# A change to a kernel

A Trainium2 kernel in raw Bass. Each change is traced through the code before it is run; then its result is given, and at the end why.

## The inputs

From the reference program:

~~~python
kernel_name = 'mk_vit_tower_d2_tok_img1024_r4_d8ce14'
~~~

The reference program's inputs, by name, type and shape:

~~~text
x: float32 [16, 3, 96, 96]
L0_tok_W_lin: float32 [256, 768]
L0_tok_b_lin: float32 [256]
L0_tok_class_token: float32 [1, 1, 256]
L0_tok_position_embeddings: float32 [1, 37, 256]
L0_attn_w_q: float32 [256, 1024]
L0_attn_w_k: float32 [256, 1024]
L0_attn_w_v: float32 [256, 1024]
L0_attn_w_o: float32 [1024, 256]
L0_attn_rel_bias_table: float32 [32, 16]
L0_ffn_router_w: float32 [7, 256]
L0_ffn_w_gate: float32 [7, 256, 1024]
L0_ffn_w_up: float32 [7, 256, 1024]
L0_ffn_w_down: float32 [7, 1024, 256]
L0_ffn_sw_gate: float32 [1, 256, 1024]
L0_ffn_sw_up: float32 [1, 256, 1024]
L0_ffn_sw_down: float32 [1, 1024, 256]
L1_attn_W_delta: float32 [256, 256]
L1_attn_b_delta: float32 [256]
L1_attn_W_value: float32 [256, 256]
L1_attn_b_value: float32 [256]
L1_ffn_W_r: float32 [256, 256]
L1_ffn_W_k: float32 [256, 256]
L1_ffn_W_v: float32 [256, 256]
L1_ffn_mu_r: float32 [256]
L1_ffn_mu_k: float32 [256]
~~~

## The kernel

This version passes the check below. Parts that the changes do not touch are left out, as marked.

~~~python
import math
from contextlib import ExitStack
import numpy as np
import concourse.bass as bass
from concourse import mybir
F32 = mybir.dt.float32
F32R = mybir.dt.float32r
ACT = mybir.ActivationFunctionType
ALU = mybir.AluOpType
AX = mybir.AxisListType
P = 128
B = 16
# ... lines 13 to 16 left out
N = B * T
D = 256
KD = D // P
# ... lines 20 to 23 left out
INNER = HEADS * DH
HP = INNER // P
HID = 1024
KH = HID // P
E = 7
NX = E + 1
C = 2
NC = N // C
# ... lines 32 to 36 left out
TT = NT // P
# ... lines 38 to 40 left out
SLOTS = 256
ST = SLOTS // P
W1 = KD * HID
# ... lines 44 to 59 left out
def pat(a, off, *dims):
    return bass.AP(a.tensor, a.offset + off, [list(a.ap[0])] + [list(d) for d in dims])
def vit_tower(nc, patches, w_lin, par, const, table, w_q, w_k, w_v, w_o, w_gate, w_up, w_down, w_l1, rconst, out):
    ctx = ExitStack()
    with ctx:
        def sb(name, cols, dt=F32):
            return ctx.enter_context(nc.sbuf_tensor(name, [P, cols], dt))
        def sem(name):
            return ctx.enter_context(nc.semaphore(name))
        ws = sb("w_stage", 3 * W1)
        vreg = sb("v_region", PAIRS * INNER)
        hT = sb("hT", KD * N)
        xnf = sb("xn_f32", KD * NT)
        xc = sb("x_centred", KD * N)
# ... lines 74 to 78 left out
        sreg = sb("s_region", 3072)
# ... lines 80 to 85 left out
        ones = sb("ones_over_d", P)
        zero = sb("zeros", P)
        small = sb("small", 24)
        wh = sb("w_hi", 3 * W1, F32R)
        wl = sb("w_lo", 3 * W1, F32R)
# ... lines 91 to 93 left out
        ps = ctx.enter_context(nc.psum_tensor("ps", [P, 8, 512], F32))
# ... lines 95 to 108 left out
        G = KD * SLOTS
# ... lines 110 to 133 left out
        row_f, tok_w = vreg[:, r1 + 41:r1 + 56], vreg[:, r1 + 56:r1 + 66]
        L1AT = (HID // 2, HID + HID // 2, W1 + HID // 2, W1 + HID + HID // 2)
        def last_part(i):
            if i < 4:
                return wh[:, L1AT[i]:L1AT[i] + KD * D], wl[:, L1AT[i]:L1AT[i] + KD * D]
            x_h, x_l = xg(NX)
            return x_h[:, 0:KD * D], x_l[:, 0:KD * D]
# ... lines 141 to 147 stand in the diff
        XT = [(0, 4, 7, 0), (4, 8, 7, 0), (8, 10, 6, 0)]
        assert XT[-1][1] == TT * KD
        LG0, POS0, CNT0 = 0, 48, 96
        count_i = ctx.enter_context(nc.sbuf_tensor("count_i", [P, 1], mybir.dt.int32))
        row_i = ctx.enter_context(nc.sbuf_tensor("row_i", [P, 3 * TT], mybir.dt.uint32))
        s = {n: sem(n) for n in (
            "d_par d_const d_table d_l1 d_out "
            "const_set pad_set mask_set bias_mm bias_ev d_bias tok_hi tok_lo tok_mm cls_set h_ready "
# ... lines 156 to 166 stand in the diff
        d_w = [sem(f"d_w{i}") for i in range(3)]
        w_hi = [sem(f"w_hi{i}") for i in range(3)]
        w_lo = [sem(f"w_lo{i}") for i in range(3)]
        HALVES = ("g0", "u0", "g1", "u1")
        PARTS = HALVES + ("dn",)
        d_e = {n: sem(f"d_{n}") for n in PARTS}
        hi_e = {n: sem(f"hi_{n}") for n in PARTS}
        lo_e = {n: sem(f"lo_{n}") for n in PARTS}
# ... lines 175 to 177 left out
        def bank(k, cols=512, off=0):
            return ps[:, k, off:off + cols]
        def chunk(a, c, width=N):
            return pat(a, c * NC, [width, KD], [1, NC])
        def piece(a, n, rows=KH):
            if n == "dn":
                return a[:, 2 * W1:2 * W1 + rows * D]
            return pat(a[:], (n[0] == "u") * W1 + int(n[1]) * (HID // 2), [HID, KD], [1, HID // 2])
# ... lines 186 to 189 left out
        def v_bank(pair, n):
            return 2 * (pair % 2) + n if pair < PPC else 2 + n
        def qk_bank(n):
            return 4 if n == 1 else 6
        def var_bank(L, c):
            return 6 - 2 * c if L == 1 else 4 + 2 * c
        block = ctx.enter_context(nc.Block())
        @block.sync
        def _(sp):
            for i in range(3):
                for o, x, n in ((wlin_s, w_lin, KF * D // 3), (patch_s, patches, PW // 3)):
# ... lines 201 to 212 left out
            sp.dma_start(part(2).rearrange("p (k n) -> p k n", k=HP), rows(w_o, HP)).then_inc(d_w[2], 16)
# ... lines 214 to 216 left out
                sp.dma_start(pat(bias[b2 * T:(b2 + 1) * T, :], b2 * T, [T2, HEADS], [1, T]),
                             bias_q[0:T, :].rearrange("p (h k) -> p h k", h=HEADS)).then_inc(s["d_bias"], 16)
# ... lines 219 to 227 stand in the diff
                    sp.dma_start(piece(ws, n, rows).rearrange("p (k n) -> p k n", k=rows),
                                 w_down[x].rearrange("(k p) n -> p k n", p=P)[:, 0:rows, :]).then_inc(d_e[n], 16)
                else:
                    w, j = (w_gate if n[0] == "g" else w_up), int(n[1])
                    sp.dma_start(piece(ws, n),
                                 w[x].rearrange("(k p) n -> p k n", p=P)[:, :, j * (HID // 2):(j + 1) * (HID // 2)]
                                 ).then_inc(d_e[n], 16)
            def reload(n, e, rows=KH):
                sp.wait_ge(lo_e[n], e)
# ... lines 237 to 246 stand in the diff
            for n in HALVES:
                reload(n, 1)
            reload("dn", 1)
            sp.wait_ge(s["d_rows"], 16 * 2 * TT)
            sp.dma_start(x_rows[:, 0:G].rearrange("p (s n) -> p s n", s=ST),
                         xrows[0:SLOTS, :].rearrange("(s p) n -> p s n", p=P)).then_inc(s["d_x1"], 16)
            sp.dma_start(x_rows[:, G:E * G].rearrange("p (s n) -> p s n", n=D),
                         xrows[SLOTS:E * SLOTS, :].rearrange("(s p) n -> p s n", p=P)).then_inc(s["d_x2"], 16)
# ... lines 255 to 266 left out
            for c in range(C):
# ... lines 268 to 271 left out
                sp.dma_start(out.rearrange("(m p) n -> p m n", p=P)[:, :, c * NC:(c + 1) * NC],
                             chunk(tmp[5], c)).then_inc(s["d_out"], 16)
            sp.wait_ge(s["d_out"], 16 * C)
        @block.gpsimd
        def _(pool):
            g = nc.gpsimd
            g.memset(ones[:], 1.0 / D).then_inc(s["const_set"], 1)
            g.memset(zero[:], 0.0).then_inc(s["const_set"], 1)
# ... lines 280 to 283 left out
            def half_low(n, e):
                pool.wait_ge(hi_e[n], e + 1)
                g.tensor_tensor(piece(wl, n), piece(ws, n), piece(wh, n).bitcast(F32),
                                ALU.subtract).then_inc(lo_e[n], 1)
            def down_low(e, rows=KH):
                pool.wait_ge(hi_e["dn"], e + 1)
                g.tensor_tensor(piece(wl, "dn", rows), piece(ws, "dn", rows), piece(wh, "dn", rows).bitcast(F32),
                                ALU.subtract).then_inc(lo_e["dn"], 1)
            r = slice(W1 + W1 // 2, 2 * W1)
            pool.wait_ge(w_hi[1], 1)
            g.tensor_tensor(wl[:, r], ws[:, r], wh[:, r].bitcast(F32), ALU.subtract).then_inc(s["up_lo"], 1)
            for t in range(2 * HP + 1):
                if t < 2 * HP:
                    pool.wait_ge(s["maxed"], t + 1)
                    sc = pat(sreg[0:T2, :], (t % 3) * SC, [T2, 8], [1, T2])
                    g.tensor_tensor(sc, sc, pat(stat[0:T2, :], (t % 3) * 24, [1, 8], [0, T2]),
                                    ALU.subtract).then_inc(s["shifted"], 1)
                if t >= 1:
                    u = t - 1
                    pool.wait_ge(s["recip"], u + 1)
# ... lines 304 to 312 stand in the diff
                n = tokens(t)
                for k in range(2):
                    g.indirect_dma_start(xrows, bass.IndirectOffsetOnAxis(ap=row_i[0:n, k * TT + t:k * TT + t + 1], axis=0),
                                         xt_f[0:n, t * D:(t + 1) * D], None).then_inc(s["d_rows"], 16)
            half_low("u0", 1)
            half_low("u1", 1)
            down_low(1)
            pool.wait_ge(s["count_set"], 1)
            with pool.If(pool.value_load(count_i[0:1, 0:1]) <= SLOTS):
                for e in range(1, E):
                    half_low("u0", e + 1)
                    half_low("u1", e + 1)
                    down_low(e + 1)
                def fetch(t):
                    n = tokens(t)
                    for k, o in ((0, back0), (1, back1)):
# ... lines 329 to 335 stand in the diff
                    fetch(t)
                half_low("u0", NX)
                fetch(TT - 1)
                down_low(NX, KH // 2)
# ... lines 340 to 345 left out
            with pool.Else():
                def dense_expert(e):
                    def weigh(u):
                        pool.wait_ge(s["gate_mul"], e * 16 + (u + 1 - BACK))
# ... lines 350 to 353 left out
                    def low(u):
                        pool.wait_ge(s["hid_hi"], e * 16 + (u + 1 - BACK))
                        g.tensor_tensor(hid_l[:, (u % 4) * NC:(u % 4 + 1) * NC],
                                        wprod_b[:, (u % 2) * NC:(u % 2 + 1) * NC],
                                        hid_h[:, (u % 4) * NC:(u % 4 + 1) * NC].bitcast(F32),
                                        ALU.subtract).then_inc(s["hid_lo"], 1)
# ... lines 360 to 387 left out
        def _(act):
            a = nc.scalar
            def log_exp_tables():
                a.preload_act_table_set("natural_log_exp_and_others")
# ... lines 392 to 400 left out
            def preload(func, j):
                a.activation(small[:, 8 + j:9 + j], eps[:, 0:1], func)
            def square(L, c):
                act.wait_ge(s["ln_xc"], 2 * L + c + 1)
                a.activation(chunk(sq[:], c), chunk(xc[:], c), ACT.Square).then_inc(s["ln_sq"], 1)
            def root(L, c):
                r = rstd[:, c * NC:(c + 1) * NC]
                act.wait_ge(s["ln_var"], 2 * L + c + 1)
                a.activation(r, bank(var_bank(L, c), NC), ACT.Ln, bias=eps[:, 0:1]).then_inc(s["ln_log"], 1)
                act.wait_ge(s["ln_log"], 2 * L + c + 1)
                a.activation(r, r, ACT.Exp, scale=-0.5).then_inc(s["ln_rs"], 1)
            def high(L, c):
                act.wait_ge(s["ln_xn"], 2 * L + c + 1)
                a.activation(chunk(xh[:], c, NT), chunk(xnf[:], c, NT), ACT.Copy).then_inc(s["ln_hi"], 1)
# ... lines 415 to 452 left out
            for t in range(2 * HP + 2):
                if t >= 2:
# ... lines 455 to 458 left out
                    a.activation(pat(ptb[0:T2, :], (v % 2) * SC, [SC // 2, 2], [1, SC // 2]),
                                 pat(ps[0:T2, 2, :], 0, [512, 2], [1, SC // 2]), ACT.Copy).then_inc(s["pt_ev"], 1)
# ... lines 461 to 469 left out
                if t < 2 * HP:
                    act.wait_ge(s["shifted"], t + 1)
                    sc = sreg[0:T2, (t % 3) * SC:(t % 3 + 1) * SC]
                    a.activation(sc, sc, ACT.Exp).then_inc(s["expd"], 1)
                if t >= 2:
                    act.wait_ge(s["ctx_mm"], v + 1)
                    hp, c = v // 2, v % 2
                    a.activation(ctx_h[:, hp * N + c * NC:hp * N + (c + 1) * NC], bank(4 + v % 2, NC),
                                 ACT.Copy).then_inc(s["ctx_hi"], 1)
            act.dma_start(rcb, rconst).then_inc(s["d_rc"], 16)
# ... lines 480 to 497 stand in the diff
                if not (isinstance(e, int) and e == 0 and u < 2):
                    act.wait_ge(s["gate_mul"], done + (u - 1))
                a.activation(silu_b[:, (u % 2) * NC:(u % 2 + 1) * NC], bank(2 * (u % 2), NC),
                             ACT.Silu).then_inc(s["silu_ok"], 1)
            def shared_high(u):
                act.wait_ge(s["gate_mul"], u + 1)
                if u >= 4:
                    act.wait_ge(s["dn_mm"], u - 3)
                a.activation(hid_h[:, (u % 4) * NC:(u % 4 + 1) * NC], prod_b[:, (u % 2) * NC:(u % 2 + 1) * NC],
                             ACT.Copy).then_inc(s["hid_hi"], 1)
            def tokens_copy(i):
                n0, n1, b, o = XT[i]
                act.wait_ge(s["xt_mm"], i + 1)
                a.activation(xt_f[:, n0 * P:n1 * P], bank(b, (n1 - n0) * P, o), ACT.Copy).then_inc(s["xt_ok"], 1)
# ... lines 512 to 528 stand in the diff
                a.activation(xg(e)[0], src, ACT.Copy).then_inc(s["g_xh"], 1)
            rows_high(1)
            act.wait_ge(s["gu_mm"], FRONT)
            piece_high("g1", 1)
            piece_high("u1", 1)
            act.wait_ge(s["dn_mm"], FRONT)
            piece_high("dn", 1)
            def last_high():
                act.wait_ge(s["d_l1"], 16)
                for i in range(5):
                    r = slice(i * KD * D, (i + 1) * KD * D)
                    a.activation(last_part(i)[0], l1_s[:, r], ACT.Copy).then_inc(s["l1_hi"], 1)
            def back_silu(i):
                act.wait_ge(s["b_mm"], i + 1)
                a.activation(silu_k[:, (i % 2) * NC:(i % 2 + 1) * NC], bank(2 * (i % 2), NC),
                             ACT.Silu).then_inc(s["b_silu"], 1)
            def back_high(i):
                act.wait_ge(s["b_mul"], i + 1)
                a.activation(bh_h[:, i * NC:(i + 1) * NC], prod_k[:, (i % 2) * NC:(i % 2 + 1) * NC],
                             ACT.Copy).then_inc(s["b_hi"], 1)
            def scale_second(t):
                n = tokens(t)
                act.wait_ge(d_back[t], 32)
                a.activation(back1[0:n, t * D:(t + 1) * D], back1[0:n, t * D:(t + 1) * D], ACT.Copy,
                             scale=tok_w[0:n, TT + t:TT + t + 1]).then_inc(s["r_scaled"], 1)
# ... lines 554 to 562 left out
            def dense_expert(e):
                def high(u):
                    act.wait_ge(s["weighted"], e * 16 + (u - 13))
                    act.wait_ge(s["dn_mm"], e * 16 + (u - 3 - BACK))
                    a.activation(hid_h[:, (u % 4) * NC:(u % 4 + 1) * NC], wprod_b[:, (u % 2) * NC:(u % 2 + 1) * NC],
                                 ACT.Copy).then_inc(s["hid_hi"], 1)
# ... lines 569 to 574 left out
            with act.If(act.value_load(count_i[0:1, 0:1]) <= SLOTS):
                def gathered_expert(e):
# ... lines 577 to 581 left out
                    def high(i):
                        act.wait_ge(s["g_mul"], x * 4 + (i + 1))
                        a.activation(gh_h[:, i * G:(i + 1) * G], prod_g[:, (i % 2) * G:(i % 2 + 1) * G],
                                     ACT.Copy).then_inc(s["g_hi"], 1)
# ... lines 586 to 606 left out
                    o = (e % 2) * G
                    a.activation(y_s[:, o:o + D], bank(4, D), ACT.Copy).then_inc(s["y_ok"], 1)
                    act.wait_ge(s["y_ok"], 2 * e)
                    y0 = YLAST if final else x * SLOTS
# ... lines 611 to 616 stand in the diff
                for e in range(1, NX):
                    gathered_expert(e)
                back((3, 4))
            with act.Else():
                def all_high(e):
                    act.wait_ge(s["gate_mul"], e * 16 - BACK)
                    for n in HALVES:
# ... lines 624 to 629 stand in the diff
                    dense_expert(e)
                act.wait_ge(s["gate_mul"], NX * 16 - BACK)
                piece_high("g0", NX)
                piece_high("u0", NX)
                act.wait_ge(s["dn_mm"], NX * 16 - BACK)
                piece_high("dn", NX, KH // 2)
# ... lines 636 to 643 left out
            def previous(c):
                act.wait_ge(s["ln_xn"], 8 + 2 * c)
                for k in (1, 0):
                    for m in range(KD):
                        j = 2 * k + m
                        a.activation(pat(tmp[(4, 1)[k]], m * N + c * NC, [T, BC], [1, T]),
                                     pat(xnf[:], m * XW + c * BC * (T + 1), [T + 1, BC], [1, T]),
                                     ACT.Copy, scale=small[:, 4 + j:5 + j]).then_inc(s["mix_mul"], 1)
            def mix_high(c):
                for k in (1, 0):
                    act.wait_ge(s["mix_ok"], 4 * c + 4 - 2 * k)
                    a.activation(chunk((xh[:, 0:KD * N], xk_h)[k], c), chunk(tmp[2 + k], c),
                                 ACT.Copy).then_inc(s["mix_hi"], 1)
# ... lines 657 to 679 left out
        def _(dve):
            v = nc.vector
            chain = [0]
            def link(ins):
                chain[0] += 1
                ins.then_inc(s["dve_chain"], 1)
                dve.wait_ge(s["dve_chain"], chain[0])
            def sub(o, x, hi):
                return v.tensor_tensor(o, x, hi.bitcast(F32), ALU.subtract)
            def w_low(p, n):
                return sub(wl[:, p * W1:p * W1 + n], ws[:, p * W1:p * W1 + n],
                           wh[:, p * W1:p * W1 + n]).then_inc(w_lo[p], 1)
            for i in range(3):
                for j, (o, x, h, n) in enumerate(((wl, wlin_s, wh, KF * D // 3), (patch_l, patch_s, patch_h, PW // 3))):
                    r = slice(i * n, (i + 1) * n)
                    dve.wait_ge(s["tok_hi"], 2 * i + j + 1)
                    sub(o[:, r], x[:, r], h[:, r]).then_inc(s["tok_lo"], 1)
# ... lines 697 to 703 left out
            for i, (m, c) in enumerate(MC):
                dve.wait_ge(s["tok_mm"], i + 1)
                v.scalar_tensor_tensor(out=pat(hT[:], m * N + c * NC + 1, [T, BC], [1, NP]),
                                       in0=bank(4 + i, NPC).rearrange("p (b n) -> p b n", b=BC),
                                       scalar=pb[:, PB_BLIN + m:PB_BLIN + m + 1],
                                       in1=pat(pb[:], PB_POS + m * T + 1, [0, BC], [1, NP]),
                                       op0=ALU.add, op1=ALU.add).then_inc(s["h_ready"], 1)
            def centre(L, c):
                dve.wait_ge(s["ln_mean"], 2 * L + c + 1)
                v.tensor_tensor(chunk(xc[:], c), chunk(hT[:], c), pat(bank(2 * c), 0, [0, KD], [1, NC]),
                                ALU.subtract).then_inc(s["ln_xc"], 1)
            def normal(L, c):
                dve.wait_ge(s["ln_rs"], 2 * L + c + 1)
                v.tensor_tensor(chunk(xnf[:], c, NT), chunk(xc[:], c), pat(rstd[:], c * NC, [0, KD], [1, NC]),
                                ALU.mult).then_inc(s["ln_xn"], 1)
            def low(L, c):
                dve.wait_ge(s["ln_hi"], 2 * L + c + 1)
                sub(chunk(xl[:], c, NT), chunk(xnf[:], c, NT), chunk(xh[:], c, NT)).then_inc(s["ln_lo"], 1)
            def norm(L):
                centre(L, 0)
# ... lines 724 to 744 left out
            for t in range(2 * HP + 3):
                if t < 2 * HP:
# ... lines 747 to 751 left out
                    v.tensor_tensor(pat(sc, 0, [PPC * T2, 2], [T2, PPC], [1, T2]),
                                    pat(ps[0:T2, 0, :], 0, [512, 2], [T2, PPC], [1, T2]),
                                    pat(bias[0:T2, :], 2 * hp * T2, [T2, 2], [0, PPC], [1, T2]),
                                    ALU.add).then_inc(s["sc_ev"], 1)
                    dve.wait_ge(s["sc_ev"], t + 1)
                    v.tensor_reduce(stat[0:T2, (t % 3) * 24:(t % 3) * 24 + 8], sc.rearrange("p (g k) -> p g k", g=8),
                                    AX.X, ALU.max).then_inc(s["maxed"], 1)
# ... lines 759 to 761 left out
                if 1 <= t <= 2 * HP:
# ... lines 763 to 765 left out
                    v.tensor_reduce(sm, pat(sreg[0:T2, :], (u % 3) * SC, [T2, 8], [1, T2]),
                                    AX.X, ALU.add).then_inc(s["summed"], 1)
# ... lines 768 to 772 left out
                if t >= 3:
# ... lines 774 to 777 left out
                    sub(ctx_l[:, r], bank(4 + u % 2, NC), ctx_h[:, r]).then_inc(s["ctx_lo"], 1)
            def piece_low(n, e):
                dve.wait_ge(hi_e[n], e + 1)
                sub(piece(wl, n), piece(ws, n), piece(wh, n)).then_inc(lo_e[n], 1)
            def add_attention(i):
                m, c = MC[i]
# ... lines 784 to 809 stand in the diff
                    dve.wait_ge(s["dn_mm"], u - 3)
                r = slice((u % 4) * NC, (u % 4 + 1) * NC)
                sub(hid_l[:, r], prod_b[:, (u % 2) * NC:(u % 2 + 1) * NC], hid_h[:, r]).then_inc(s["hid_lo"], 1)
# ... lines 813 to 815 left out
            def rank_experts():
# ... lines 817 to 825 left out
                v.tensor_tensor(pat(sel_r, 0, [8, TT], [1, E]), pat(selm, 0, [E, TT], [1, E]),
                                pat(rcb, RB_REAL, [1, TT], [0, E]), ALU.mult).then_inc(s["sel_set"], 1)
            def shift_logits():
                link(v.tensor_reduce(mx5, pat(lg, 0, [8, TT], [1, E]), AX.X, ALU.max))
                v.tensor_tensor(pat(ex, 0, [E, TT], [1, E]), pat(lg, 0, [8, TT], [1, E]),
                                pat(mx5, 0, [1, TT], [0, E]), ALU.subtract).then_inc(s["rt_shift"], 1)
            def token_weights():
                dve.wait_ge(s["rt_exp"], 1)
                link(v.tensor_tensor(ex, ex, selm, ALU.mult))
                link(v.tensor_reduce(sm5, pat(ex, 0, [E, TT], [1, E]), AX.X, ALU.add))
                link(v.reciprocal(sm5, sm5))
                v.memset(pat(comb, E, [8, TT]), 1.0).then_inc(s["comb_set"], 1)
                v.tensor_tensor(pat(comb, 0, [8, TT], [1, E]), pat(ex, 0, [E, TT], [1, E]),
                                pat(sm5, 0, [1, TT], [0, E]), ALU.mult).then_inc(s["comb_set"], 1)
            def rows():
                dve.wait_ge(s["pos_mm"], 1)
# ... lines 842 to 848 left out
                v.tensor_scalar(pat(rowb, E - 1, [E, TT]), pat(rowb, E - 1, [E, TT]),
                                float(SLOTS - ZROW), None, ALU.add)
                link(v.tensor_reduce(row_f[:, 0:2 * TT], pat(pick, 0, [E, 2 * TT], [1, E]), AX.X, ALU.add))
                v.tensor_copy(row_i[:, 0:2 * TT], row_f[:, 0:2 * TT]).then_inc(s["rows_set"], 1)
                v.tensor_copy(count_i[:], count).then_inc(s["count_set"], 1)
            def late_rows():
# ... lines 855 to 868 stand in the diff
                v.tensor_tensor(hT[:, r], hT[:, r], bank(4 + i, NC), ALU.add).then_inc(done, 1)
            dve.wait_ge(s["d_const"], 16)
            for u in range(FRONT):
                r = slice((u % 2) * NC, (u % 2 + 1) * NC)
                dve.wait_ge(s["silu_ok"], u + 1)
                if u >= 2:
                    dve.wait_ge(s["hid_hi"], u - 1)
                    dve.wait_ge(s["hid_lo"], u - 1)
# ... lines 877 to 895 stand in the diff
                if u == 10:
                    dve.wait_ge(s["dn_mm"], KH)
                    add_shared(0, s["acc_ok"])
                    add_shared(1, s["acc_ok"])
            shared_low(FRONT - 1)
            def rows_low(e):
# ... lines 902 to 904 left out
                sub(pat(x_l, 0, [SLOTS, KD], [1, SLOTS]), pat(src, 0, [SLOTS, KD], [1, SLOTS]) if e == 1 else src,
                    pat(x_h, 0, [SLOTS, KD], [1, SLOTS])).then_inc(s["g_xl"], 1)
# ... lines 907 to 919 left out
            def weigh(t):
# ... lines 921 to 923 left out
                v.scalar_tensor_tensor(out=back0[0:n, o:o + D], in0=back0[0:n, o:o + D],
                                       scalar=tok_w[0:n, t:t + 1], in1=back1[0:n, o:o + D],
                                       op0=ALU.mult, op1=ALU.add).then_inc(s["mixed"], 1)
# ... lines 927 to 935 left out
            def last_low(i):
                dve.wait_ge(s["l1_hi"], i + 1)
                sub(last_part(i)[1], l1_s[:, i * KD * D:(i + 1) * KD * D], last_part(i)[0]).then_inc(s["l1_lo"], 1)
            def dense_expert(e):
                for u in range(16):
                    dve.wait_ge(s["silu_ok"], e * 16 + (u + 1 - BACK))
                    dve.wait_ge(s["weighted"], e * 16 + (u - 15))
                    r = slice((u % 2) * NC, (u % 2 + 1) * NC)
                    v.tensor_tensor(prod_b[:, r], silu_b[:, r], bank(2 * (u % 2) + 1, NC),
                                    ALU.mult).then_inc(s["gate_mul"], 1)
            with dve.If(dve.value_load(count_i[0:1, 0:1]) <= SLOTS):
                def gathered_expert(e):
                    x, final = e - 1, e == E
                    def gate(i):
                        dve.wait_ge(s["g_silu"], x * 4 + (i + 1))
                        v.tensor_tensor(pat(prod_g, (i % 2) * G, [SLOTS, 2], [1, SLOTS]),
                                        pat(silu_g, (i % 2) * G, [SLOTS, 2], [1, SLOTS]),
                                        pat(bank(2 * (i % 2)), SLOTS, [512, 2], [1, SLOTS]),
                                        ALU.mult).then_inc(s["g_mul"], 1)
                    def low(i):
                        dve.wait_ge(s["g_hi"], x * 4 + (i + 1))
                        sub(gh_l[:, i * G:(i + 1) * G], prod_g[:, (i % 2) * G:(i % 2 + 1) * G],
                            gh_h[:, i * G:(i + 1) * G]).then_inc(s["g_lo"], 1)
                    gate(0)
# ... lines 960 to 965 stand in the diff
                        rows_low(e + 1)
                    low(2)
                    gate(3)
                    low(3)
# ... lines 970 to 988 left out
                def weigh_late(t):
# ... lines 990 to 992 left out
                    v.scalar_tensor_tensor(out=back0[0:n, o:o + D], in0=back2[0:n, o:o + D],
                                           scalar=comb[0:n, t * 8 + E - 1:t * 8 + E], in1=back0[0:n, o:o + D],
                                           op0=ALU.mult, op1=ALU.add).then_inc(s["z_ok"], 1)
                def add_routed(m, c):
                    r = slice(m * N + c * NC, m * N + (c + 1) * NC)
                    v.tensor_tensor(hT[:, r], hT[:, r], pat(bank(4 - 2 * m), c * NC, [1, NC]),
                                    ALU.add).then_inc(s["h_ready"], 1)
                for c, t0, t1 in ((0, 0, 3), (1, 3, TT)):
# ... lines 1001 to 1003 left out
                    if c == 1:
                        dve.wait_ge(s["acc1_ok"], 2)
                    for m in range(KD):
                        add_routed(m, c)
            with dve.Else():
                dve.wait_ge(s["d_rows"], 16 * 2 * TT)
# ... lines 1010 to 1015 stand in the diff
                    v.tensor_copy(cbc[:, e * N:e * N + 512], bank(b)).then_inc(s["cb_ev"], 1)
                    v.tensor_copy(cbc[:, e * N + 512:(e + 1) * N], bank(b + 1, N - 512)).then_inc(s["cb_ev"], 1)
                dense_expert(1)
                with dve.Fori(2, NX) as e:
                    for n in ("g0", "g1"):
                        piece_low(n, e)
                    dve.wait_ge(hi_e["dn"], e + 1)
                    sub(piece(wl, "dn"), piece(ws, "dn"), piece(wh, "dn")).then_inc(lo_e["dn"], 1)
# ... lines 1024 to 1085 left out
            for c in range(C):
# ... lines 1087 to 1090 left out
                sub(chunk(xk_l, c), chunk(tmp[4], c), chunk(xk_h, c)).then_inc(s["k_lo"], 1)
# ... lines 1092 to 1095 left out
            for m in range(KD):
# ... lines 1097 to 1101 left out
                v.tensor_tensor(tmp[5][:, r], hT[:, r], tmp[2][:, r], ALU.add).then_inc(s["out_ok"], 1)
        @block.tensor
        def _(pe):
            mm = nc.tensor.matmul
# ... lines 1106 to 1109 left out
            for k in range(KF):
                pe.wait_ge(s["tok_lo"], 2 * (k // 2) + 2)
                for i, (m, c) in enumerate(MC):
                    w_ = slice(k * D + m * P, k * D + (m + 1) * P)
                    x_ = slice(k * NP * B + c * NPC, k * NP * B + (c + 1) * NPC)
                    w = three(bank(4 + i, NPC), wh[:, w_], wl[:, w_], patch_h[:, x_], patch_l[:, x_],
                              k == 0, k == KF - 1)
                    if k == KF - 1:
                        w.then_inc(s["tok_mm"], 1)
            def mean(L, c):
                pe.wait_ge(s["h_ready"], 4 * L + 2 * c + 2)
                for k in range(KD):
                    w = mm(bank(2 * c, NC), ones[:], hT[:, k * N + c * NC:k * N + (c + 1) * NC],
                           start=(k == 0), stop=(k == KD - 1))
                w.then_inc(s["ln_mean"], 1)
            def variance(L, c):
                pe.wait_ge(s["ln_sq"], 2 * L + c + 1)
                for k in range(KD):
                    w = mm(bank(var_bank(L, c), NC), ones[:], sq[:, k * N + c * NC:k * N + (c + 1) * NC],
                           start=(k == 0), stop=(k == KD - 1))
                w.then_inc(s["ln_var"], 1)
# ... lines 1131 to 1180 left out
            def output(m, c, k0, k1):
                for k in range(k0, k1):
                    w_ = slice(2 * W1 + k * D + m * P, 2 * W1 + k * D + (m + 1) * P)
                    x_ = slice(k * N + c * NC, k * N + (c + 1) * NC)
                    w = three(bank(6 - 2 * c + m, NC), wh[:, w_], wl[:, w_], ctx_h[:, x_], ctx_l[:, x_],
                              k == 0, k == HP - 1)
                if k1 == HP:
                    w.then_inc(s["wo_mm"], 1)
            pe.wait_ge(s["v_ev_act"], PPC)
            pe.wait_ge(s["v_ev_dve"], PPC)
            for t in range(2 * HP + 2):
# ... lines 1192 to 1225 left out
                else:
                    m, late = t % 2, t >= 2 * HP
                    pe.wait_ge(s["q_ev"] if m == 0 else s["k_ev"], 2 * HP)
                    pe.wait_ge(w_lo[2], 2)
                    pe.wait_ge(s["ctx_lo"], 2 * HP - 3 if late else 2 * HP - 7)
                    output(m, 0, *((4, HP - 1) if late else (0, 4)))
                if t >= 2:
# ... lines 1233 to 1236 left out
                    for g in range(8):
# ... lines 1238 to 1240 left out
                        w = mm(ps[64 * hd:64 * hd + 64, 4 + u % 2, (g % 4) * T2:(g % 4 + 1) * T2],
                               v_all[0:T2, vo:vo + DH], ptb[0:T2, po:po + T2], start=True, stop=True)
                    w.then_inc(s["ctx_mm"], 1)
            pe.wait_ge(s["ctx_lo"], 2 * HP - 1)
            output(0, 0, HP - 1, HP)
            output(1, 0, HP - 1, HP)
            pe.wait_ge(s["ctx_lo"], 2 * HP)
# ... lines 1248 to 1258 stand in the diff
                if not (shared and u < 2):
                    pe.wait_ge(s["gate_mul"], u - 1 if shared else e * 16 + (u - 1 - BACK))
                for q in range(2):
                    for k in range(KD):
                        w_ = slice(q * W1 + k * HID + j * P, q * W1 + k * HID + (j + 1) * P)
                        x_ = slice(k * NT + c * NC, k * NT + (c + 1) * NC)
                        w = three(bank(2 * (u % 2) + q, NC), wh[:, w_], wl[:, w_], xh[:, x_], xl[:, x_],
                                  k == 0, k == KD - 1)
                w.then_inc(s["gu_mm"], 1)
# ... lines 1268 to 1277 left out
            def logits():
                pe.wait_ge(s["ln_lo"], 4)
                for t in range(TT):
                    for k in range(KD):
                        w = mm(bank(6, E, LG0 + t * 8), xnf[:, k * NT + t * P:k * NT + (t + 1) * P],
                               pb[:, PB_WR + k * E:PB_WR + (k + 1) * E], start=(k == 0), stop=(k == KD - 1))
                w.then_inc(s["rt_mm"], 1)
            def turn_tokens(i):
                n0, n1, b, o = XT[i]
                if i == 1:
                    pe.wait_ge(s["xt_ok"], 1)
                if i == 2:
                    pe.wait_ge(s["count_set"], 1)
                for n in range(n0, n1):
                    t, k = n // KD, n % KD
                    w = nc.tensor.transpose(bank(b, P, o + (n - n0) * P),
                                            xnf[:, k * NT + t * P:k * NT + (t + 1) * P], ident)
                w.then_inc(s["xt_mm"], 1)
            def positions():
                pe.wait_ge(s["sel_set"], 2)
# ... lines 1298 to 1302 left out
                w.then_inc(s["pos_mm"], 1)
            def turn_rows(e):
                if e == 1:
                    pe.wait_ge(s["d_x1"], 16)
                    pe.wait_ge(s["gate_mul"], FRONT - 1)
                else:
                    pe.wait_ge(s["d_x2"], 16)
                for k in range(KD):
                    for st in range(ST):
                        o = bank(0, P, k * SLOTS + st * P) if e == 1 else bank(4 + k, P, SLOTS + st * P)
                        w = nc.tensor.transpose(o, x_rows[:, (e - 1) * G + st * D + k * P:(e - 1) * G + st * D + (k + 1) * P],
                                                ident)
                w.then_inc(s["xg_mm"], 1)
            def half_ready(j, e):
                pe.wait_ge(lo_e[f"g{j}"], e + 1)
                pe.wait_ge(lo_e[f"u{j}"], e + 1)
# ... lines 1319 to 1326 stand in the diff
                if u == KH:
# ... lines 1328 to 1344 stand in the diff
                for i in range(BACK + 2):
                    if i < BACK:
# ... lines 1347 to 1355 left out
                    if i >= 2:
                        j = i - 2
                        if j == 0:
                            pe.wait_ge(lo_e["dn"], NX + 1)
# ... lines 1360 to 1558 left out
~~~

## The check

Each version is built for the chip and then run in the instruction-level simulator with its race detector on. The run must end, and the outputs must be finite and agree with the reference within bounds. A version can fail by a data race, a semaphore race, a deadlock, NaN or inf, wrong values, a read of memory that it has not written, or a refusal by the build. The simulator fills memory that was never written with NaN and refuses most reads of bytes that still belong to an earlier tile.

## Change 1, to the kernel above

~~~diff
--- before.py
+++ after.py
@@ -141,7 +141,8 @@
         tmp = [vreg[:, o:o + KD * N] for o in [L1W + k * KD * N for k in range(4)] + [0, KD * N]]
         silu_k, prod_k = ptb[:, 2 * NC:4 * NC], sreg[:, 4 * G:4 * G + 2 * NC]
         silu_b, prod_b, wprod_b = (sreg[:, k * 2 * NC:(k + 1) * 2 * NC] for k in range(3))
-        route = sreg[:, 1800:3072]
+        route = sreg[:, 4 * G + 2 * NC:3072]
+        ex = route[:, 0:35]
         bias_q = ptb[:, 0:HEADS * T]
         cbe = ptb[:, 0:N]
         ident = cb[:, CB_ID:CB_ID + P]
@@ -156,11 +157,11 @@
             "ln_mean ln_xc ln_sq ln_var ln_log ln_rs ln_xn ln_hi ln_lo "
             "v_mm v_ev_act v_ev_dve q_mm k_mm q_ev k_ev sc_mm sc_ev maxed shifted expd summed recip normed "
             "pt_mm pt_ev ctx_mm ctx_hi ctx_lo wo_mm "
-            "d_rc d_zero d_zero_y d_rows d_x1 d_x2 xt_mm xt_ok sel_set pos_mm count_set rows_set tokw_set acc_ok acc1_ok "
+            "d_rc d_zero d_rows d_x1 d_x2 xt_mm xt_ok sel_set pos_mm count_set rows_set acc_ok acc1_ok "
             "g_mm g_silu g_mul g_hi g_lo xg_mm g_xh g_xl g_y y_ok r_scaled mixed z_ok t_mm "
             "b_mm b_silu b_mul b_hi b_lo b_dn "
             "rt_mm rt_shift rt_exp dve_chain comb_set cb_mm cb_ev "
-            "up_lo gu_mm silu_ok gate_mul "
+            "up_lo dn0_hi dn0_lo gu_mm silu_ok gate_mul "
             "weighted cbe_set hid_hi hid_lo dn_mm moe_mm l1_hi l1_lo ra_mm ra_sig "
             "mix_mul mix_ok mix_hi mix_lo mixr_lo rk_mm r_sig k_relu k_sq k_hi k_lo vv_mm gated out_ok out0_ok").split()}
         d_patch = [sem(f"d_patch{i}") for i in range(3)]
@@ -219,9 +220,9 @@
             sp.dma_start(xrows[0:E * SLOTS, :].rearrange("(p r) n -> p (r n)", p=P).rearrange("p (a b) -> p a b", b=P),
                          pat(zero[:], 0, [0, E * SLOTS * D // P // P], [1, P])).then_inc(s["d_zero"], 16)
             sp.dma_start(yrows[YLAST - SLOTS:YLAST, :].rearrange("(p r) n -> p (r n)", p=P).rearrange("p (a b) -> p a b", b=P),
-                         pat(zero[:], 0, [0, SLOTS * D // P // P], [1, P])).then_inc(s["d_zero_y"], 16)
+                         pat(zero[:], 0, [0, SLOTS * D // P // P], [1, P])).then_inc(s["d_zero"], 16)
             sp.dma_start(yrows[ZROW:ZROW + P, :].rearrange("p (a b) -> p a b", b=P),
-                         pat(zero[:], 0, [0, D // P], [1, P])).then_inc(s["d_zero_y"], 16)
+                         pat(zero[:], 0, [0, D // P], [1, P])).then_inc(s["d_zero"], 16)
             def load(n, e, rows=KH):
                 x = e % NX
                 if n == "dn":
@@ -237,10 +238,10 @@
                 load(n, e, rows)
             sp.wait_ge(w_lo[0], 1)
             load("g0", 0)
-            load("g1", 0)
             sp.wait_ge(w_lo[1], 1)
             sp.wait_ge(s["up_lo"], 1)
             load("u0", 0)
+            load("g1", 0)
             load("u1", 0)
             sp.wait_ge(w_lo[2], 2)
             load("dn", 0)
@@ -304,9 +305,10 @@
                     sc = pat(sreg[0:T2, :], (u % 3) * SC, [T2, 8], [1, T2])
                     g.tensor_tensor(sc, sc, pat(stat[0:T2, :], (u % 3) * 24 + 16, [1, 8], [0, T2]),
                                     ALU.mult).then_inc(s["normed"], 1)
+            half_low("u0", 0)
+            pool.wait_ge(s["ln_lo"], 3)
             half_low("u1", 0)
-            down_low(0)
-            pool.wait_ge(s["d_zero"], 16)
+            pool.wait_ge(s["d_zero"], 48)
             pool.wait_ge(s["rows_set"], 1)
             for t in range(TT):
                 pool.wait_ge(s["xt_ok"], (1, 1, 2, 2, 3)[t])
@@ -329,7 +331,6 @@
                         g.indirect_dma_start(o[0:n, t * D:(t + 1) * D], None, yrows[0:YLAST, :],
                                              bass.IndirectOffsetOnAxis(ap=row_i[0:n, k * TT + t:k * TT + t + 1], axis=0)
                                              ).then_inc(d_back[t], 16)
-                pool.wait_ge(s["d_zero_y"], 32)
                 pool.wait_ge(d_y[0], 16 * (E // 2))
                 pool.wait_ge(d_y[1], 16 * (E // 2))
                 for t in range(TT - 1):
@@ -480,18 +481,21 @@
             def piece_high(n, e, rows=KH):
                 act.wait_ge(d_e[n], e * 16 + 16)
                 a.activation(piece(wh, n, rows), piece(ws, n, rows), ACT.Copy).then_inc(hi_e[n], 1)
+            def shared_down_high(i):
+                h = slice(2 * W1 + i * W1 // 2, 2 * W1 + (i + 1) * W1 // 2)
+                act.wait_ge(d_e["dn"], 16)
+                a.activation(wh[:, h], ws[:, h], ACT.Copy).then_inc(s["dn0_hi"], 1)
             piece_high("g0", 0)
+            piece_high("u0", 0)
+            square(1, 0)
             piece_high("g1", 0)
-            square(1, 0)
-            piece_high("u0", 0)
+            root(1, 0)
             piece_high("u1", 0)
-            root(1, 0)
+            high(1, 0)
+            preload(ACT.Silu, 7)
             act.wait_ge(s["wo_mm"], 4)
-            piece_high("dn", 0)
-            high(1, 0)
+            shared_down_high(0)
             square(1, 1)
-            root(1, 1)
-            preload(ACT.Silu, 7)
             def silu(e, u):
                 done = 0 if isinstance(e, int) and e == 0 else e * 16 - BACK
                 act.wait_ge(s["gu_mm"], done + (u + 1))
@@ -512,17 +516,23 @@
             for u in range(FRONT):
                 silu(0, u)
                 if u == 0:
+                    shared_high(0)
+                    log_exp_tables()
+                    root(1, 1)
+                    preload(ACT.Silu, 7)
+                if u == 1:
                     high(1, 1)
-                if u >= 1:
+                    shared_down_high(1)
+                if u >= 2:
                     shared_high(u - 1)
-                if u in (2, 3, 5):
-                    tokens_copy((2, 3, 5).index(u))
-                if u == 6:
-                    act.wait_ge(s["rt_shift"], 1)
-                    a.activation(route[:, 80:115], route[:, 80:115], ACT.Exp).then_inc(s["rt_exp"], 1)
+                if u in (3, 4, 6):
+                    tokens_copy((3, 4, 6).index(u))
                 if u in (7, 8):
                     piece_high(("g0", "u0")[u - 7], 1)
             shared_high(FRONT - 1)
+            def weight_exponentials():
+                act.wait_ge(s["rt_shift"], 1)
+                a.activation(ex, ex, ACT.Exp).then_inc(s["rt_exp"], 1)
             def rows_high(e):
                 act.wait_ge(s["xg_mm"], e)
                 src = bank(0) if e == 1 else pat(bank(4), SLOTS, [512, KD], [1, SLOTS])
@@ -611,6 +621,8 @@
                     act.dma_start(yrows[y0:y0 + SLOTS, :].rearrange("(s p) n -> p s n", p=P),
                                   y_s[:, o:o + G].rearrange("p (s n) -> p s n", s=ST)).then_inc(d_y[e % 2], 16)
                     piece_high("dn", e + 1, KH // 2 if final else KH)
+                    if e == 1:
+                        weight_exponentials()
                     if final:
                         for t in range(3):
                             scale_second(t)
@@ -624,6 +636,7 @@
                         piece_high(n, e)
                     act.wait_ge(s["dn_mm"], e * 16 - BACK)
                     piece_high("dn", e)
+                weight_exponentials()
                 dense_expert(1)
                 with act.Fori(2, NX) as e:
                     all_high(e)
@@ -784,26 +797,29 @@
                 r = slice(m * N + c * NC, m * N + (c + 1) * NC)
                 dve.wait_ge(s["wo_mm"], i + 1)
                 v.tensor_tensor(hT[:, r], hT[:, r], bank(6 - 2 * c + m, NC), ALU.add).then_inc(s["h_ready"], 1)
+            def shared_down_low(i, done):
+                h = slice(2 * W1 + i * W1 // 2, 2 * W1 + (i + 1) * W1 // 2)
+                dve.wait_ge(s["dn0_hi"], i + 1)
+                sub(wl[:, h], ws[:, h], wh[:, h]).then_inc(done, 1)
             add_attention(0)
             add_attention(1)
+            piece_low("g0", 0)
             centre(1, 0)
-            piece_low("g0", 0)
+            add_attention(2)
             piece_low("g1", 0)
-            piece_low("u0", 0)
-            add_attention(2)
+            normal(1, 0)
+            low(1, 0)
             add_attention(3)
-            normal(1, 0)
             centre(1, 1)
-            low(1, 0)
             dve.wait_ge(s["d_rc"], 16)
             v.tensor_copy(tri_r, rcb[:, RB_TRI:RB_TRI + P])
             v.tensor_copy(one_r, rcb[:, RB_ONES:RB_ONES + P])
             v.memset(sel_r.bitcast(F32), 0.0).then_inc(s["sel_set"], 1)
             dve.wait_ge(s["sel_set"], 1)
-            normal(1, 1)
-            lg, gt, eq = route[:, 0:40], route[:, 120:365], route[:, 365:610]
-            rank, selm, mx5, sm5 = route[:, 610:645], route[:, 645:680], route[:, 680:685], route[:, 685:690]
-            ex, rowb, pick = route[:, 80:115], route[:, 690:725], route[:, 725:795]
+            shared_down_low(0, s["dn0_lo"])
+            gt, eq = sreg[:, 1800:2045], sreg[:, 2045:2290]
+            rank, selm, mx5, sm5 = route[:, 40:75], route[:, 75:110], route[:, 110:115], route[:, 115:120]
+            rowb, pick, lg = route[:, 120:155], route[:, 155:225], route[:, 225:265]
             def shared_low(u):
                 dve.wait_ge(s["hid_hi"], u + 1)
                 if u >= 4:
@@ -855,14 +871,14 @@
                 o = row_f[:, 2 * TT:3 * TT]
                 link(v.tensor_tensor(o, pat(rowb, E - 1, [E, TT]), pat(selm, E - 1, [E, TT]), ALU.mult))
                 link(v.tensor_scalar(o, o, float(ZROW), None, ALU.add))
-                v.tensor_copy(row_i[:, 2 * TT:3 * TT], o).then_inc(s["tokw_set"], 1)
+                v.tensor_copy(row_i[:, 2 * TT:3 * TT], o)
             def choice_weights():
                 for k in range(2):
                     w = v.scalar_tensor_tensor(out=pat(pick, k * 35, [E, TT], [1, E]), in0=pat(rank, 0, [E, TT], [1, E]),
                                                scalar=float(k), in1=pat(comb, 0, [8, TT], [1, E]),
                                                op0=ALU.is_equal, op1=ALU.mult)
                 link(w)
-                v.tensor_reduce(tok_w, pat(pick, 0, [E, 2 * TT], [1, E]), AX.X, ALU.add).then_inc(s["tokw_set"], 1)
+                v.tensor_reduce(tok_w, pat(pick, 0, [E, 2 * TT], [1, E]), AX.X, ALU.add)
             def add_shared(i, done):
                 m, c = MC[i]
                 r = slice(m * N + c * NC, m * N + (c + 1) * NC)
@@ -877,19 +893,20 @@
                 v.tensor_tensor(prod_b[:, r], silu_b[:, r], bank(2 * (u % 2) + 1, NC),
                                 ALU.mult).then_inc(s["gate_mul"], 1)
                 if u == 0:
+                    shared_low(0)
+                    normal(1, 1)
+                if u == 1:
                     low(1, 1)
-                if u >= 1:
+                if u >= 2:
                     shared_low(u - 1)
-                if u == 1:
+                if u == 2:
                     rank_experts()
                     shift_logits()
                 if u == 3:
+                    shared_down_low(1, lo_e["dn"])
+                if u == 4:
                     rows()
-                if u == 7:
-                    token_weights()
                 if u == 9:
-                    dve.wait_ge(s["comb_set"], 2)
-                    choice_weights()
                     late_rows()
                 if u == 8:
                     piece_low("g0", 1)
@@ -960,6 +977,10 @@
                     low(0)
                     gate(1)
                     low(1)
+                    if e == 2:
+                        token_weights()
+                        dve.wait_ge(s["comb_set"], 2)
+                        choice_weights()
                     piece_low("g0", e + 1)
                     gate(2)
                     if not final:
@@ -1010,6 +1031,7 @@
                 dve.wait_ge(s["d_x1"], 16)
                 dve.wait_ge(s["d_x2"], 16)
                 dve.wait_ge(s["xg_mm"], 1)
+                token_weights()
                 for e in range(E):
                     dve.wait_ge(s["cb_mm"], e + 1)
                     b = 2 * (e % 2)
@@ -1248,11 +1270,9 @@
             output(0, 1, 0, HP // 2)
             mean(1, 0)
             output(0, 1, HP // 2, HP)
-            output(1, 1, 0, HP // 2)
+            output(1, 1, 0, 1)
             variance(1, 0)
-            output(1, 1, HP // 2, HP)
-            mean(1, 1)
-            variance(1, 1)
+            output(1, 1, 1, HP)
             def gate_up(e, u):
                 shared = isinstance(e, int) and e == 0
                 c, j = unit(u) if shared else (u // KH, u % KH)
@@ -1319,8 +1339,9 @@
             half_ready(0, 0)
             pe.wait_ge(s["ln_lo"], 3)
             gate_up(0, 0)
+            mean(1, 1)
             gate_up(0, 1)
-            logits()
+            variance(1, 1)
             for u in range(2, FRONT):
                 if u == KH // 2:
                     half_ready(1, 0)
@@ -1328,17 +1349,21 @@
                     pe.wait_ge(s["ln_lo"], 4)
                 gate_up(0, u)
                 if u == 2:
+                    pe.wait_ge(s["dn0_lo"], 1)
+                if u == 6:
                     pe.wait_ge(lo_e["dn"], 1)
                 if u == KH + 2:
                     pe.wait_ge(s["xt_ok"], 3)
                     pe.wait_ge(s["count_set"], 1)
-                if u == 3:
+                if u == 4:
                     positions()
                 if u == FRONT - 1:
                     turn_rows(1)
                 down(0, u - 2, first=u - 2 in (0, KH))
-                if u in (2, 3, 5):
-                    turn_tokens((2, 3, 5).index(u))
+                if u == 2:
+                    logits()
+                if u in (3, 4, 6):
+                    turn_tokens((3, 4, 6).index(u))
             down(0, FRONT - 2)
             down(0, FRONT - 1)
             def back():
~~~

### Trace

1. Hunks in order.
 - `route` becomes `sreg[:, 4 * G + 2 * NC:3072]`, with `ex` on its first 35 columns.
 - Semaphores `d_zero_y` and `tokw_set` go; `dn0_hi` and `dn0_lo` come.
 - SP: three zeroing DMAs all count on `d_zero`; the shared `g1` load moves after `u0`.
 - Pool: `half_low("u0", 0)` added, a wait on `ln_lo` 3 added, `down_low(0)` removed, `d_zero` wait 48, `d_zero_y` wait removed.
 - ACT: shared weight splits reordered; `piece_high("dn", 0)` replaced by two `shared_down_high` halves; `root(1, 1)` and `high(1, 1)` moved into the FRONT loop; the routing Exp moved to the expert branches.
 - DVE: `shared_down_low` halves; norm steps, ranking, row and weight steps moved; routing scratch columns changed.
 - PE: `mean(1, 1)` now follows `gate_up(0, 0)`, `variance(1, 1)` follows `gate_up(0, 1)`; `logits`, `positions` and `turn_tokens` shift by a step.

2. Scratch columns. G = KD * SLOTS = 512, so `prod_k` starts at 2048 and `route` begins where it ends, at 2048 + 2·NC. The names used in `route` end at 265. T is left out, but with NC near 300 `route` holds over 400 columns. `gt` and `eq` at 1800 to 2290 are filled by `rank_experts` during FRONT, when `prod_b`, `silu_b` and `wprod_b` take 6·NC columns from 0. The exact NC is left out, but the old `route` also started at 1800. No overlap with `prod_b`, `silu_b` or `wprod_b` shows in the printed lines.

3. `d_zero`. Three DMAs add 16 each, and Pool waits for 48, the total. The Trainium skill on DMA warns that partial counts of a shared semaphore say nothing about one DMA; the full sum does mean all landed. Later `fetch` calls on Pool sit behind that wait. This closes.

4. Weight loads. `u0` on Pool waits `hi_e["u0"]` ≥ 1, given by `piece_high("u0", 0)` on ACT, which follows the ACT loop that waited for `ctx_mm` through its last trip. All earlier score and key matmuls precede that on PE, so `wl` and `wh` of part 1 are free. The Pool wait on `ln_lo` 3 is met by `low(1, 0)` on DVE, which needs `high(1, 0)` on ACT; neither needs Pool's `u1`. No cycle here.

5. First norm chunk. PE: `mean(1, 0)` writes bank 0; DVE `centre(1, 0)` reads bank 0; ACT `square(1, 0)`; PE `variance(1, 0)` writes bank `6 - 2 * 0` = 6, whose earlier content `add_attention(0)` read before. ACT `root(1, 0)`, DVE `normal(1, 0)`, ACT `high(1, 0)`, DVE `low(1, 0)` gives `ln_lo` = 3. PE `pe.wait_ge(s["ln_lo"], 3)` then `gate_up(0, 0)` writes banks 0 and 1. The read of bank 0 by `centre(1, 0)` precedes `ln_lo` 3 on DVE, so this chunk is ordered.

6. Second norm chunk. Does the same protection hold for bank 2? `mean(1, 1)` uses `bank(2 * c, NC)` = bank 2 and ends in `.then_inc(s["ln_mean"], 1)`, value 4. DVE `centre(1, 1)` does `dve.wait_ge(s["ln_mean"], 2 * L + c + 1)` = 4 and then reads `pat(bank(2 * c), 0, ...)` = bank 2.
 The next PE instruction group is `gate_up(0, 1)`. Its output is `bank(2 * (u % 2) + q, NC)`, so for u = 1 banks 2 and 3. The first matmul, q = 0, k = 0, overwrites bank 2.

7. Which wait could hold `gate_up(0, 1)` back? Its only printed wait is guarded by `if not (shared and u < 2)`, which is false for u = 1. The lines from `def gate_up` to that test are contiguous between the hunk and the listing. The last PE wait before it is `mean`'s own `h_ready` ≥ 8, met by `add_attention(3)`, which DVE issues before `centre(1, 1)`. Nothing on PE waits for `ln_xc` 4 before this write.
 Formerly `variance(1, 1)` stood between: it waits `ln_sq` 4, which comes from `square(1, 1)`, which waits `ln_xc` 4. That chain ordered the read before the write. Now `variance(1, 1)` comes after `gate_up(0, 1)`.

8. Effect. PE writes land in issue order, and the gate matmul starts directly behind the mean matmul, while DVE starts reading only once `ln_mean` reaches 4. The read of bank 2 and the write of bank 2 are unordered. The Trainium skill on PSUM says a TensorE write and a VectorE read of one bank and quadrant at once is a collision that the chip does not arbitrate. The chance does not depend on a rare schedule: `centre(1, 1)` cannot begin before `mean(1, 1)` ends. This is a data race.

9. Is the point reached? DVE reaches `centre(1, 1)` after `low(1, 0)` and `add_attention(3)`; PE passes `half_ready(0, 0)` with `g0` from DVE and `u0` from Pool. ACT before that waits only for `d_e`, `ln_xc` 3, `ln_var` 3, `ln_xn` 3 and `wo_mm` 4, all produced by lines already traced. The run gets there.

10. The `dn` counts. `piece_high("dn", 0)` used to raise `hi_e["dn"]` to 1; `shared_down_high` raises only `dn0_hi`. So `piece_high("dn", 1)` leaves `hi_e["dn"]` at 1. Pool's `down_low(1)` does `pool.wait_ge(hi_e["dn"], e + 1)` = 2. The next increment is `piece_high("dn", 2)`, which needs `d_e["dn"]` = 48, from a reload that waits `lo_e["dn"]` ≥ 2. `lo_e["dn"]` is 1 after `shared_down_low(1, lo_e["dn"])`, and its second increment is Pool's blocked `down_low(1)`. That is a cycle, so a deadlock follows on the first routed expert, in either branch since `down_low(1)` precedes the If.

11. Remaining places. The second `preload(ACT.Silu, 7)` rewrites a column on ACT after `shared_high(0)`, which waits `gate_mul` 1, itself behind `dn0_hi` 1 on DVE; ordered. `weight_exponentials` and `token_weights` pair up in both branches: `rt_shift` is given in FRONT at u = 2, `rt_exp` by ACT, then `comb_set` by DVE. In the gathered branch ACT's Exp is in expert 1 and DVE's wait in expert 2, no cycle. Hidden users of `tokw_set` cannot be judged.

12. Weighing. Two faults stand: the bank 2 race between `centre(1, 1)` and `gate_up(0, 1)`, and the `hi_e["dn"]` deadlock. The race lies at the second shared gate unit, well before expert 1's down weights are split, and holds on every schedule. The forecast is that the race detector reports bank 2 first; the deadlock is the alternative if that report is not raised at once.

Verdict before the run: it fails with a data race (chance of passing: 2 in 100).

### Result

The version failed with a data race.

~~~text
PsumBankConflict: PSUM bank conflict (core 0): DVE READ(ps) and the earlier PE WRITE(ps) both use PSUM bank 2, partitions 0-31, and nothing orders them: the earlier instruction is PE instruction #909 and engine DVE is only synchronized with PE instructions through #903.
Prior Instruction I-3730 :  PE Matmult out=[dt.float32@ps_set+1024:[[4096, 128], [1, 296]]] in=[dt.float32r@xn_hi_set+640:[[1280, 128], [1, 296]], dt.float32r@w_lo_set+1152:[[6144, 128], [1, 128]]] start_tensor_calc=False stop_tensor_calc=True tile_size=(128, 128) tile_position=(0, 0) 
Current Instruction I-1889 : DVE TensorTensor wait:S[ln_mean]>=4 out=[dt.float32@x_centred_set+296:[[1184, 128], [592, 2], [1, 296]]] in=[dt.float32@hT_set+296:[[1184, 128], [592, 2], [1, 296]], dt.float32@ps_set+1024:[[4096, 128], [0, 2], [1, 296]]] op=AluOpType.subtract  update:S[ln_xc]++1
~~~

## Trying a fix

Steps 6 to 8: bank 2, `ln_mean` 4 and the `centre(1, 1)` read are the DVE side, #909 the `gate_up(0, 1)` write. `ln_xc` 4 must precede it. The moved `root(1, 1)` likely leaves bank 4 equally open before `down(0, 0)`; step 10's `hi_e["dn"]` lacks a count.

~~~diff
--- before.py
+++ after.py
@@ -485,5 +485,5 @@
                 h = slice(2 * W1 + i * W1 // 2, 2 * W1 + (i + 1) * W1 // 2)
                 act.wait_ge(d_e["dn"], 16)
-                a.activation(wh[:, h], ws[:, h], ACT.Copy).then_inc(s["dn0_hi"], 1)
+                a.activation(wh[:, h], ws[:, h], ACT.Copy).then_inc((s["dn0_hi"], hi_e["dn"])[i], 1)
             piece_high("g0", 0)
             piece_high("u0", 0)
@@ -800,5 +800,5 @@
             def shared_down_low(i, done):
                 h = slice(2 * W1 + i * W1 // 2, 2 * W1 + (i + 1) * W1 // 2)
-                dve.wait_ge(s["dn0_hi"], i + 1)
+                dve.wait_ge((s["dn0_hi"], hi_e["dn"])[i], 1)
                 sub(wl[:, h], ws[:, h], wh[:, h]).then_inc(done, 1)
             add_attention(0)
@@ -1341,4 +1341,5 @@
             gate_up(0, 0)
             mean(1, 1)
+            pe.wait_ge(s["ln_xc"], 4)
             gate_up(0, 1)
             variance(1, 1)
@@ -1351,4 +1352,5 @@
                 if u == 2:
                     pe.wait_ge(s["dn0_lo"], 1)
+                    pe.wait_ge(s["ln_log"], 4)
                 if u == 6:
                     pe.wait_ge(lo_e["dn"], 1)
~~~

`centre(1, 1)` and the Ln of `root(1, 1)` now finish before PE reuses banks 2 and 4. Neither needs a later PE instruction, so the waits form no cycle. The second down half raises `hi_e["dn"]` to 1 and `piece_high("dn", 1)` to 2, which frees `down_low(1)`. The remaining risk is a left-out alias of `sq` or the routing scratch, whose users the change reordered. A pass is more likely than not. Chance of passing: 77 in 100.

The patched version deadlocked.

~~~text
DeadlockException: Deadlock detected!
simulate(): machine quiescent with 55 timeline(s) still parked — deadlock:
  core 0 I-1558: parked on SemWait { wait: SyncWait { sync_type: semaphore, id: 117, ant_name: Some("ln_xc"), wait_mode: sem_ge_imm, wait_value: Some(5), wait_reg: None }, receive_overhead_ns: 8 }
  core 0 I-1560: parked on DeviceAcquire { device: Engine { engine: Activation, component: WAIT_STAGE }, role: OTHER, parts: DeviceParts { mask: 65535, mode: 0 } }
  core 0 I-1562: parked on DeviceAcquire { device: Engine { engine: Activation, component: WAIT_STAGE }, role: OTHER, parts: DeviceParts { mask: 65535, mode: 0 } }
  core 0 I-1564: parked on DeviceAcquire { device: Engine { engine: Activation, component: WAIT_STAGE }, role: OTHER, parts: DeviceParts { mask: 65535, mode: 0 } }
[cut]
~~~

### A second try, on top of the first

The first fault is gone; the run ends in a deadlock it hid. The cut message shows ACT waiting for `ln_xc` 5, likely `square(2, 0)`, so DVE never reached `centre(2, 0)`. `link` raises the Python counter `chain[0]` while both branches are built, but only one branch raises `dve_chain`. The change moved three links of `token_weights` and one of `choice_weights` into the gathered branch and three more into `Else`. After the branches the counter is 7 ahead while the gathered run added 4, so a later, left-out link likely waits 3 too high. The dense branch would stop at its first link. Both branches need the same start and total: `choice_weights` can order itself by `comb_set` 3, and `Else` must take back the other three.

~~~diff
--- before.py
+++ after.py
@@ -878,5 +878,6 @@
                                                scalar=float(k), in1=pat(comb, 0, [8, TT], [1, E]),
                                                op0=ALU.is_equal, op1=ALU.mult)
-                link(w)
+                w.then_inc(s["comb_set"], 1)
+                dve.wait_ge(s["comb_set"], 3)
                 v.tensor_reduce(tok_w, pat(pick, 0, [E, 2 * TT], [1, E]), AX.X, ALU.add)
             def add_shared(i, done):
@@ -1032,4 +1033,5 @@
                 dve.wait_ge(s["d_x2"], 16)
                 dve.wait_ge(s["xg_mm"], 1)
+                chain[0] -= 3
                 token_weights()
                 for e in range(E):
~~~

Each branch now raises `dve_chain` by three from one common base, and the Python counter leaves the branches three higher, so later links match. `comb_set` reaches 3 only after the wait for 2, and the reduction still waits for its input. The risk is a left-out link inside a branch or an alias in a later part that this deadlock kept from running. The count explains the stop fully, which makes a pass likely. Chance of passing: 88 in 100.

The patched version passed the check.

The patched version passed, which bears out three `dve_chain` counts for the branch taken. The `link` behind the branches that would have stopped DVE is in left-out lines. ACT's stop at `ln_xc` 5, a value that belongs to `square(2, 0)` behind its branches, points to the gathered branch, so the instructions in `Else` were likely not exercised. The patched version was not run on a chip. The patch cures the faults and keeps the moved steps, but gives up the overlap of `gate_up(0, 1)` with `centre(1, 1)` and of `down(0, 0)` with the Ln of `root(1, 1)`. The bank 4 wait rests on left-out lines of `down`; neither it nor the `hi_e["dn"]` edit was tested alone.

## Why change 1 failed

For bank 2 the rule is the race detector's: a PE write and a DVE read of one bank need an order. In the passing kernel `variance(1, 1)` gave it before any shared unit, since its `ln_sq` 4 rests on `square(1, 1)`, which waits for `ln_xc` 4. The PSUM page of the Trainium skill agrees that such an overlap collides in one bank and quadrant, so a chip would be exposed to an error or wrong data.

The runs showed a second fault. `link` counts in Python while both branches are built, but the chip executes one of them, so both must start from one count and add the same. Before the change the calls of `token_weights` and `choice_weights` stood in the loop over FRONT, ahead of the branches, and each of their links was counted exactly once.

The trace in hindsight. The forecast before the run was right. Steps 6 and 7 decided it: the same bank, the skipped `gate_mul` wait and the moved `variance(1, 1)`.

Step 11's "pair up in both branches" is false. It follows `rt_shift`, `rt_exp` and `comb_set` but leaves out `dve_chain`. In the Else, `token_weights` would wait for four counts that only the gathered branch gives, and any link behind the branches would wait too high after either of them. The first try ended in a deadlock, and correcting the counts alone turned that into a pass. Step 12 therefore counts at least one fault too few; the possible conflict on bank 4 was not settled.

Step 9's list of ACT waits leaves out `ln_log` 3 in `root(1, 0)`, which ACT raises itself; its conclusion stands.

Step 10's second fault follows from the printed lines: `hi_e["dn"]` stays at 1 while `down_low(1)` waits for 2. It was not run by itself, since the first try already gave the second shared half to that semaphore.

Step 1 is wrong that `high(1, 1)` moved into the FRONT loop. It already stood there at u = 0 and moved to u = 1; only `root(1, 1)` came in from before the loop.

To carry over. When PE steps between a write into a PSUM bank and the next matmul into that bank are added, removed or reordered, check which wait orders the other engine's read before the overwrite, and whether it still stands ahead of that matmul. When a helper that counts in Python is moved into a branch, check that both branches start from one count and add the same.
